# A change to a kernel

A Trainium2 kernel in Tile for eight cores. Each change is traced through the code before it is run; then its result is given, and at the end why.

## The inputs

From the reference program:

~~~python
kernel_name = 'mk_prb_d1_jaxref_r8_53a8ca'
_drawn_inputs = setup_float32
def setup_float32(seed: int=0):
    np.random.seed(seed)
    _w = jnp.asarray
    def _L0_attn_setup():
        import math
        import jax, jax.numpy as jnp
        import numpy as np
        B, T, C, H = (1, 512, 128, 16)
        HD = C // H
        def get_slopes(n):
            def pow2(n):
                start = 2 ** (-2 ** (-(math.log2(n) - 3)))
                return [start * start ** i for i in range(n)]
            if math.log2(n).is_integer():
                return pow2(n)
            cp2 = 2 ** math.floor(math.log2(n))
            return pow2(cp2) + get_slopes(2 * cp2)[0::2][:n - cp2]
        key = jax.random.key(0)
        ks = jax.random.split(key, 5)
        x = jax.random.normal(ks[0], (B, T, C), dtype=jnp.float32)
        mk = lambda k: 0.02 * jax.random.normal(k, (C, C), dtype=jnp.float32)
        return {'x': x, 'Wq': mk(ks[1]), 'bq': jnp.zeros((C,), jnp.float32), 'Wk': mk(ks[2]), 'bk': jnp.zeros((C,), jnp.float32), 'Wv': mk(ks[3]), 'bv': jnp.zeros((C,), jnp.float32), 'Wo': 0.02 / math.sqrt(24) * jax.random.normal(ks[4], (C, C), dtype=jnp.float32), 'bo': jnp.zeros((C,), jnp.float32)}
    _L0_attn_in = _L0_attn_setup()
    def _L0_ffn_setup():
        import jax, jax.numpy as jnp
        import numpy as np
        D_MODEL = 128
        HIDDEN = 512
        NUM_EXPERTS = 8
        TOP_K = 2
        DEPTH = 12
        DEPTH_SCALE = 1.0 / np.sqrt(DEPTH)
        key = jax.random.key(0)
        k_x, k_r, k_g, k_u, k_d = jax.random.split(key, 5)
        s_in = 1.0 / np.sqrt(D_MODEL)
        s_hid = 1.0 / np.sqrt(HIDDEN)
        return {'x': jax.random.normal(k_x, (2, 256, D_MODEL), dtype=jnp.float32), 'Wr': jax.random.normal(k_r, (D_MODEL, NUM_EXPERTS), dtype=jnp.float32) * s_in, 'Wg': jax.random.normal(k_g, (NUM_EXPERTS, D_MODEL, HIDDEN), dtype=jnp.float32) * s_in, 'Wu': jax.random.normal(k_u, (NUM_EXPERTS, D_MODEL, HIDDEN), dtype=jnp.float32) * s_in, 'Wd': jax.random.normal(k_d, (NUM_EXPERTS, HIDDEN, D_MODEL), dtype=jnp.float32) * s_hid}
    _L0_ffn_in = _L0_ffn_setup()
    _d = {'L0_attn_x': _L0_attn_in['x'], 'L0_attn_Wq': _L0_attn_in['Wq'], 'L0_attn_bq': _L0_attn_in['bq'], 'L0_attn_Wk': _L0_attn_in['Wk'], 'L0_attn_bk': _L0_attn_in['bk'], 'L0_attn_Wv': _L0_attn_in['Wv'], 'L0_attn_bv': _L0_attn_in['bv'], 'L0_attn_Wo': _L0_attn_in['Wo'], 'L0_attn_bo': _L0_attn_in['bo'], 'L0_ffn_Wr': _L0_ffn_in['Wr'], 'L0_ffn_Wg': _L0_ffn_in['Wg'], 'L0_ffn_Wu': _L0_ffn_in['Wu'], 'L0_ffn_Wd': _L0_ffn_in['Wd']}
    _x0 = _d['L0_attn_x']
    _d['L0_attn_x'] = jax.random.normal(jax.random.fold_in(jax.random.key(0), 1), (4, 1024, 128), dtype=_x0.dtype)
    del _x0
    return _d
def setup_float32(seed=0):
    import zlib
    import numpy as np
    out = dict(_drawn_inputs(seed))
    spreads = {'L0_attn_bq': (0.0, 0.8),
     'L0_attn_bk': (0.0, 0.8),
     'L0_attn_bv': (0.0, 0.8),
     'L0_attn_bo': (0.0, 0.1)}
    factors = {'L0_attn_Wq': 8.0, 'L0_attn_Wk': 8.0, 'L0_attn_Wv': 8.0, 'L0_attn_Wo': 8.0}
    for name, (base, spread) in spreads.items():
        noise = np.random.default_rng([zlib.crc32(name.encode()), seed]).standard_normal(out[name].shape)
        drawn = base * np.exp(spread * noise) if base else spread * noise
        out[name] = jnp.asarray(drawn.astype(out[name].dtype))
    for name, factor in factors.items():
        out[name] = (out[name] * factor).astype(out[name].dtype)
    return out
def setup_inputs():
    return {k: jnp.asarray(v).astype(jnp.bfloat16) for k, v in setup_float32(0).items()}
~~~

## The kernel

This version passes the check below. Lines that stand in the diff are not repeated here, as marked.

~~~python
import math
import ml_dtypes
import numpy as np
import concourse.bass as bass
from concourse import mybir
BF = mybir.dt.bfloat16
F32 = mybir.dt.float32
U32 = mybir.dt.uint32
AF = mybir.ActivationFunctionType
ALU = mybir.AluOpType
AX = mybir.AxisListType
NH = 16
HD = 8
SC = 1.0 / math.sqrt(8.0)
CAP = 192
HC = CAP // 2
NBF = ml_dtypes.bfloat16
def input_shard_spec():
    return {"L0_attn_x": (("core_a", "core_b"), None, None)}
def _f32cols(a):
    a = np.ascontiguousarray(a.astype(np.float32))
    return a.view(np.uint16).view(NBF)
def _consts():
    slopes = np.array([2.0 ** (-0.5 * (i + 1)) for i in range(NH)], np.float64) * math.sqrt(8.0)
    s_hi = slopes.astype(NBF)
    s_mid = (slopes - s_hi.astype(np.float64)).astype(NBF)
    cc = np.zeros((4, 1024 + 512 + 128 + 256), NBF)
    k = np.arange(1024)
    cc[0, 0:1024] = (k // 8) * 8 - 1024
    cc[1, 0:1024] = k % 8 + 1
    cc[2:4, 0:1024] = 1.0
    q = 2 * np.arange(512)
    cc[0, 1024:1536] = (q // 8) * 8 - 1024
    cc[1, 1024:1536] = q % 8 + 1
    cc[2:4, 1024:1536] = 1.0
    for h in range(8):
        cc[0, 1536 + 16 * h + 8 : 1536 + 16 * h + 10] = 1.0
        cc[1, 1536 + 16 * h + 10 : 1536 + 16 * h + 12] = 1.0
        cc[2, 1536 + 16 * h + 12 : 1536 + 16 * h + 14] = 1.0
        for g in range(2):
            o = 1664 + 128 * g + 16 * h
            a, b = s_hi[8 * g + h], s_mid[8 * g + h]
            cc[2, o + 8 : o + 12] = np.array([a, b, a, b])
            cc[0:2, o + 12] = -a
    st = np.zeros((128, 128 + 16 + CAP + 128 + 128), NBF)
    st[:, 0:128] = np.eye(128)
# ... lines 47 to 53 stand in the diff
    st[:, o + 128 : o + 256] = 1.0
    s2 = np.zeros((128, 8 + 8 + 32), np.float32)
    s2[:, 0:8] = np.arange(8)[None, :]
    s2[:, 8:16] = np.arange(8)[None, :] * CAP
    dyn = np.zeros((2, 128, 64 + 4), NBF)
    for hb in range(2):
        p = np.arange(128)[:, None]
        c = np.arange(64)[None, :]
        dyn[hb, :, 0:64] = np.where(p <= 2 * c + hb, 0.0, -30000.0)
        dyn[hb, :, 64:68] = _f32cols(np.tile(np.array([[1.0 - hb, float(hb)]]), (128, 1)))
    return cc, st, s2, dyn
def kernel(tc, ins, outs):
    nc = tc.nc
    x = ins["L0_attn_x"]
    out = outs[0]
    cc_np, st_np, s2_np, dyn_np = _consts()
    cc_d = nc.inline_tensor(cc_np, name="cc_const")
    st_d = nc.inline_tensor(st_np, name="st_const")
    s2_d = nc.inline_tensor(s2_np, name="s2_const")
    dyn_d = nc.inline_tensor(dyn_np, name="dyn_const")
    ydr = tc.dram_tile([8 * CAP, 128], BF, name="ydr")
    with (
        tc.sbuf_pool(name="cst", bufs=1) as cst,
        tc.sbuf_pool(name="wk", bufs=4) as wk,
# ... lines 78 to 115 stand in the diff
        wu = cst.tile([128, 8, 512], BF, name="wu")
# ... lines 117 to 123 stand in the diff
        uv = ins["L0_ffn_Wu"][:, :, :].rearrange("e p f -> p e f")
        dv = ins["L0_ffn_Wd"][:, :, :].rearrange("e (k p) c -> p e k c", p=128)
# ... lines 126 to 221 stand in the diff
        ixf = cst.tile([128, 4, 2], F32, name="ixf")
        oh = cst.tile([128, 4, 2, 8], F32, name="oh")
        sm = cst.tile([128, 4, 8], BF, name="sm")
        base = cst.tile([128, 4, 8], F32, name="base")
        posm = cst.tile([128, 4, 8], F32, name="posm")
        slot = cst.tile([128, 4, 2], F32, name="slot")
        sidx = cst.tile([128, 4, 2], U32, name="sidx")
        ww = cst.tile([128, 4, 2], F32, name="ww")
        xn_own = cst.tile([128, 4, 128], BF, name="xn_own")
        pm = cst.tile([128, 8, 4, CAP], BF, name="pm")
        xg = cst.tile([128, 8, CAP], BF, name="xg")
        yg = cst.tile([128, 4, 2, 128], BF, name="yg")
        ydv = ydr[:].rearrange("(e j p) c -> e p j c", j=2, p=HC)
        def route1():
            lg_ps = ps.tile([128, 4, 8], F32, name="lg_ps", tag="gu", bufs=3)
            for t in range(4):
                nc.tensor.matmul(lg_ps[:, t, :], xq[:, 128 * t : 128 * t + 128], wr[:], start=True, stop=True)
            nc.vector.tensor_copy(lg[:], lg_ps[:])
            for t in range(4):
                nc.vector.max(mx[:, t, :], lg[:, t, :])
            for t in range(4):
                nc.vector.max_index(ix[:, t, :], mx[:, t, :], lg[:, t, :])
            nc.vector.tensor_copy(ixf[:], ix[:, :, 0:2])
            i8b = iota8.rearrange("p (a b e) -> p a b e", a=1, b=1).broadcast_to([128, 4, 2, 8])
            ixb = ixf[:].rearrange("p t (k o) -> p t k o", o=1).broadcast_to([128, 4, 2, 8])
            nc.vector.tensor_tensor(oh[:], i8b, ixb, ALU.is_equal)
            nc.vector.tensor_tensor(sm[:], oh[:, :, 0, :], oh[:, :, 1, :], ALU.add)
            xo_ps = ps.tile([128, 4, 128], BF, name="xo_ps", tag="gu", bufs=3)
            for t in range(4):
                nc.tensor.transpose(xo_ps[:, t, :], xq[:, 128 * t : 128 * t + 128], ident)
            nc.vector.tensor_copy(xn_own[:], xo_ps[:])
        def route2():
            cum = ps.tile([128, 4, 8], F32, name="cum", tag="gu", bufs=3)
            for t in range(4):
                nc.tensor.matmul(cum[:, t, :], tri, sm[:, t, :], start=True, stop=(t == 0))
                for t2 in range(t):
                    nc.tensor.matmul(cum[:, t, :], ones, sm[:, t2, :], start=False, stop=(t2 == t - 1))
            nc.vector.scalar_tensor_tensor(posm[:], sm[:], -1024.0, cum[:], ALU.mult, ALU.add)
            nc.vector.tensor_scalar_add(posm[:], posm[:], 1024.0)
            ecb = ecap.rearrange("p (a e) -> p a e", a=1).broadcast_to([128, 4, 8])
            nc.vector.tensor_tensor(base[:], cum[:], ecb, ALU.add)
        def route3():
            bb = base[:].rearrange("p t (k e) -> p t k e", k=1).broadcast_to([128, 4, 2, 8])
            nc.vector.tensor_tensor(oh[:], oh[:], bb, ALU.mult)
            nc.vector.tensor_reduce(slot[:], oh[:], AX.X, ALU.add)
            nc.vector.tensor_scalar_min(slot[:], slot[:], float(8 * CAP - 1))
            nc.vector.tensor_copy(sidx[:], slot[:])
            dl = cst.tile([128, 4], F32, name="dl")
            nc.vector.tensor_tensor(dl[:], mx[:, :, 1], mx[:, :, 0], ALU.subtract)
            ex = cst.tile([128, 4], F32, name="ex")
            nc.scalar.activation(ex[:], dl[:], AF.Exp)
            dn = cst.tile([128, 4], F32, name="dn")
            nc.vector.tensor_scalar_add(dn[:], ex[:], 1.0)
            nc.vector.reciprocal(dn[:], dn[:])
            nc.vector.tensor_scalar_mul(ww[:, :, 0], dn[:], float(0.5 / math.sqrt(12.0)))
            nc.vector.tensor_tensor(ww[:, :, 1], ww[:, :, 0], ex[:], ALU.mult)
        def gather(e):
# ... lines 279 to 285 stand in the diff
            nc.vector.tensor_copy(xg[:, e : e + 2, :], gp[:])
        hs = {}
        def chunk(e, m):
            gu = ps.tile([128, 2, CAP], F32, name="gu", tag="gu", bufs=3)
            nc.tensor.matmul(gu[:, 0, :], wg[:, e, 128 * m : 128 * m + 128], xg[:, e, :], start=True, stop=True)
            nc.tensor.matmul(gu[:, 1, :], wu[:, e, 128 * m : 128 * m + 128], xg[:, e, :], start=True, stop=True)
            th = wk.tile([128, CAP], BF, name="th", tag="th", bufs=3)
            nc.scalar.activation(th[:], gu[:, 0, :], AF.Tanh, scale=0.5)
            sg = wk.tile([128, CAP], BF, name="sg", tag="sg", bufs=3)
            nc.vector.scalar_tensor_tensor(sg[:], th[:], 1.0, gu[:, 0, :], ALU.add, ALU.mult)
            hh = wk.tile([128, CAP], BF, name="hh", tag="hh", bufs=10)
            nc.vector.tensor_tensor(hh[:], sg[:], gu[:, 1, :], ALU.mult)
            hs[(e, m)] = hh
        def down(e):
            yp = ps.tile([HC, 2, 128], F32, name="yp", tag="gu", bufs=3)
            for j in range(2):
                for m in range(4):
                    nc.tensor.matmul(yp[:, j, :], hs[(e, m)][:, HC * j : HC * j + HC], wd[:, e, m, :], start=(m == 0), stop=(m == 3))
            ys = wk.tile([HC, 2, 128], BF, name="ys", tag="ys", bufs=3)
            nc.vector.tensor_copy(ys[:], yp[:])
            nc.sync.dma_start(out=ydv[e], in_=ys[:])
        mo = [None] * 4
        def combine(t):
            for k in range(2):
                nc.gpsimd.indirect_dma_start(out=yg[:, t, k, :], out_offset=None, in_=ydr[:, :], in_offset=bass.IndirectOffsetOnAxis(ap=sidx[:, t, k : k + 1], axis=0))
            a = cst.tile([128, 128], F32, name=f"mo{t}")
# ... lines 312 to 318 stand in the diff
                if m == 1 and e > 0:
                    moe.append(lambda e=e: down(e - 1))
# ... lines 321 to 328 stand in the diff
        evs = [cst.tile([128, 8, 128], BF, name=f"every{t}") for t in range(4)]
        fins = [cst.tile([128, 128], BF, name=f"fin{t}") for t in range(4)]
        ov = out.rearrange("b (t p two) c -> t p b (two c)", two=2, p=128)
        def send(t):
            with tc.collective(replica_groups=[list(range(8))], shared_outs=[evs[t][:]], sems=1) as c:
                (recv,) = c.sems
# ... lines 335 to 384 stand in the diff
                if t in fs and mo[t] is not None and t not in done:
                    done.append(t)
# ... lines 387 to 402 stand in the diff
~~~

## The check

Each version is built for the chip and then run in the instruction-level simulator with its race detector on. The run must end, and the outputs must be finite and agree with the reference within bounds. A version can fail by a data race, a semaphore race, a deadlock, NaN or inf, wrong values, a read of memory that it has not written, or a refusal by the build. The simulator fills memory that was never written with NaN and refuses most reads of bytes that still belong to an earlier tile. Tile gives a tile its slot at its first write; tiles of one tag take their slots in the order in which the code first writes them, while other ready work may be reordered; a deadlock over slots is found when the kernel is built.

## Change 1, to the kernel above

~~~diff
--- before.py
+++ after.py
@@ -47,7 +47,7 @@
     hm = np.zeros((128, 8))
     for h in range(8):
         hm[16 * h : 16 * h + 16, h] = 1.0
-    st[:, 128:144] = _f32cols(hm)
+    st[:, 128:136] = hm
     st[:, 144 : 144 + CAP] = np.arange(CAP)[None, :]
     o = 144 + CAP
     st[:, o : o + 128] = (np.arange(128)[:, None] < np.arange(128)[None, :]).astype(np.float32)
@@ -78,38 +78,49 @@
         tc.psum_pool(name="ps", bufs=1) as ps,
     ):
         nc.scalar.preload_act_table_set("natural_log_exp_and_others")
-        x_sb = cst.tile([128, 8, 128], BF, name="x_sb")
-        xv = x[0].rearrange("(p i) c -> p i c", i=8)
-        nc.sync.dma_start(out=x_sb[:, 0:4, :], in_=xv[:, 0:4, :])
-        nc.scalar.dma_start(out=x_sb[:, 4:8, :], in_=xv[:, 4:8, :])
+        x_sb = cst.tile([128, 2, 4, 128], BF, name="x_sb")
+        xv = x[0].rearrange("(a p i) c -> p a i c", a=2, i=4)
+        nc.sync.dma_start(out=x_sb[:, 0], in_=xv[:, 0])
+        nc.scalar.dma_start(out=x_sb[:, 1], in_=xv[:, 1])
+        wk_p = cst.tile([128, 2, 8, 16], BF, name="wk_p")
+        wq_p = cst.tile([128, 2, 2, 8, 16], BF, name="wq_p")
+        bpad = cst.tile([1, 2, 2, 8, 16], BF, name="bpad")
+        epsb = cst.tile([128, 1], F32, name="epsb")
+        va = [cst.tile([128, 4, 16, 10], BF, name=f"va{a}") for a in range(2)]
+        ph = [cst.tile([128, 16, 128], BF, name=f"ph{k}") for k in range(2)]
+        nc.vector.memset(epsb[:], 1e-5)
+        nc.vector.memset(bpad[:], 0.0)
+        nc.vector.memset(wk_p[:], 0.0)
+        nc.vector.memset(wq_p[:], 0.0)
+        for a in range(2):
+            nc.gpsimd.memset(va[a][:, :, :, 8:9], 1.0)
+        for k in range(2):
+            nc.vector.memset(ph[k][:, :, 0:64], 0.0)
         st = cst.tile([128, st_np.shape[1]], BF, name="st")
+        wqkv = cst.tile([128, 3, 128], BF, name="wqkv")
+        nc.scalar.dma_start(out=wqkv[:, 1, :], in_=ins["L0_attn_Wk"][:, :])
         nc.sync.dma_start(out=st[:], in_=st_d[:, :])
+        nc.scalar.dma_start(out=wqkv[:, 0, :], in_=ins["L0_attn_Wq"][:, :])
+        cc = cst.tile([4, cc_np.shape[1]], BF, name="cc")
+        nc.sync.dma_start(out=cc[:], in_=cc_d[:, :])
         ident = st[:, 0:128]
-        hm = st[:, 128:144].bitcast(F32)
+        hm = st[:, 128:136]
         iota = st[:, 144 : 144 + CAP]
         tri = st[:, 144 + CAP : 272 + CAP]
         ones = st[:, 272 + CAP : 400 + CAP]
+        one_row = st[0:1, 272 + CAP : 273 + CAP]
         pid = nc.gpsimd.partition_id()
         dyn = cst.tile([128, 68], BF, name="dyn")
         nc.gpsimd.dma_start(out=dyn[:], in_=dyn_d[bass.ds(pid % 2, 1), :, :].rearrange("o p f -> p (o f)"))
         cmask = dyn[:, 0:64]
         sel = dyn[:, 64:68].bitcast(F32)
-        xq_res = cst.tile([128, 4, 128], BF, name="xq_res")
-        x2 = x[0].rearrange("(t p two) c -> two p t c", two=2, p=128)
-        wqkv = cst.tile([128, 3, 128], BF, name="wqkv")
-        nc.scalar.dma_start(out=wqkv[:, 1, :], in_=ins["L0_attn_Wk"][:, :])
-        nc.scalar.dma_start(out=wqkv[:, 0, :], in_=ins["L0_attn_Wq"][:, :])
-        cc = cst.tile([4, cc_np.shape[1]], BF, name="cc")
-        nc.sync.dma_start(out=cc[:], in_=cc_d[:, :])
-        bpad = cst.tile([1, 2, 2, 8, 16], BF, name="bpad")
-        nc.gpsimd.memset(bpad[:], 0.0)
         for n, k in enumerate(("bq", "bk")):
             nc.sync.dma_start(out=bpad[:, n, :, :, 0:8], in_=ins["L0_attn_" + k][:].rearrange("(o g h d) -> o g h d", o=1, g=2, h=8), allow_slow_non_contiguous=True)
         nc.scalar.dma_start(out=wqkv[:, 2, :], in_=ins["L0_attn_Wv"][:, :])
         wr = cst.tile([128, 8], BF, name="wr")
-        nc.scalar.dma_start(out=wr[:], in_=ins["L0_ffn_Wr"][:, :])
+        nc.sync.dma_start(out=wr[:], in_=ins["L0_ffn_Wr"][:, :])
         s2 = cst.tile([128, s2_np.shape[1]], F32, name="s2")
-        nc.scalar.dma_start(out=s2[:], in_=s2_d[:, :])
+        nc.sync.dma_start(out=s2[:], in_=s2_d[:, :])
         iota8 = s2[:, 0:8]
         ecap = s2[:, 8:16]
         wg = cst.tile([128, 8, 512], BF, name="wg")
@@ -117,7 +128,8 @@
         wd = cst.tile([128, 8, 4, 128], BF, name="wd")
         bvr = cst.tile([1, 128], BF, name="bvr")
         nc.sync.dma_start(out=bvr[:], in_=ins["L0_attn_bv"][:].rearrange("(o c) -> o c", o=1))
-        nc.gpsimd.dma_start(out=xq_res[:], in_=x2[bass.ds(pid % 2, 1)].rearrange("o p t c -> (o p) t c"))
+        xq_res = cst.tile([128, 4, 128], BF, name="xq_res")
+        x2 = x[0].rearrange("(t p two) c -> two p t c", two=2, p=128)
         wo = cst.tile([128, 128], BF, name="wo")
         bo = cst.tile([128, 128], BF, name="bo")
         gv = ins["L0_ffn_Wg"][:, :, :].rearrange("e p f -> p e f")
@@ -126,96 +138,96 @@
         for e in range(0, 8, 2):
             nc.sync.dma_start(out=wg[:, e : e + 2, :], in_=gv[:, e : e + 2, :])
             nc.sync.dma_start(out=wu[:, e : e + 2, :], in_=uv[:, e : e + 2, :])
+            if e == 0:
+                nc.sync.dma_start(out=wo[:], in_=ins["L0_attn_Wo"][:, :])
             for ee in (e, e + 1):
                 nc.sync.dma_start(out=wd[:, ee], in_=dv[:, ee])
             if e == 0:
-                nc.sync.dma_start(out=wo[:], in_=ins["L0_attn_Wo"][:, :])
                 nc.sync.dma_start(out=bo[:], in_=ins["L0_attn_bo"][:].rearrange("(o c) -> o c", o=1).broadcast_to([128, 128]))
-        wk_p = cst.tile([128, 2, 8, 16], BF, name="wk_p")
-        wq_p = cst.tile([128, 2, 2, 8, 16], BF, name="wq_p")
-        nc.gpsimd.memset(wk_p[:], 0.0)
-        nc.gpsimd.memset(wq_p[:], 0.0)
-        epsb = cst.tile([128, 1], F32, name="epsb")
-        nc.gpsimd.memset(epsb[:], 1e-5)
-        va = cst.tile([128, 8, 16, 10], BF, name="va")
         nc.gpsimd.tensor_copy(wk_p[:, :, :, 0:8], wqkv[:, 1, :].rearrange("p (g h d) -> p g h d", g=2, h=8))
         for par in range(2):
             nc.gpsimd.tensor_scalar_mul(wq_p[:, par, :, :, 0:8], wqkv[:, 0, :].rearrange("p (g h d) -> p g h d", g=2, h=8), sel[:, par : par + 1])
-        nc.gpsimd.memset(va[:], 1.0)
-        ccf = cc[:]
-        kps = []
-        for g in range(2):
-            kp = ps.tile([128, 1024], F32, name="kp", tag="s", bufs=2)
+        nc.gpsimd.dma_start(out=xq_res[:], in_=x2[bass.ds(pid % 2, 1)].rearrange("o p t c -> (o p) t c"))
+        stats = cst.tile([128, 8, 6], F32, name="stats")
+        mv = [cst.tile([128, 4, 2], F32, name=f"mv{a}") for a in range(2)]
+        rstd = [cst.tile([128, 4], F32, name=f"rstd{a}") for a in range(2)]
+        lnv = [cst.tile([128, 4], F32, name=f"lnv{a}") for a in range(2)]
+        xn = cst.tile([128, 8, 128], BF, name="xn")
+        xT = [cst.tile([128, 512], BF, name=f"xT{a}") for a in range(2)]
+        kT = [cst.tile([128, 2, 512], BF, name=f"kT{a}") for a in range(2)]
+        qs = [cst.tile([128, 2, 256], BF, name=f"qs{a}") for a in range(2)]
+        qpad = [[cst.tile([128, 8, 128], BF, name=f"qpad{g}_{t}") for t in range(4)] for g in range(2)]
+        xq = cst.tile([128, 512], BF, name="xq")
+        xq0 = cst.tile([128, 512], BF, name="xq0")
+        kps, qps = [], []
+        def consts(a):
+            kp = ps.tile([128, 2, 512], F32, name="kp", tag="s", bufs=2)
             kps.append(kp)
-            for hf in range(2):
-                sl = slice(512 * hf, 512 * hf + 512)
-                nc.tensor.matmul(kp[:, sl], ccf[0:3, 1536:1664], ccf[0:3, sl], start=True, stop=False)
-                nc.tensor.matmul(kp[:, sl], bpad[:, 1, g].rearrange("o h d -> o (h d)"), ccf[0:1, 0:512] if False else st[0:1, 272 + CAP : 273 + CAP].broadcast_to([1, 512]), start=False, stop=False)
-        qps = []
-        for g in range(2):
-            qp = ps.tile([128, 512], F32, name="qp", tag="gu", bufs=3)
+            qp = ps.tile([128, 2, 256], F32, name="qp", tag="gu", bufs=3)
             qps.append(qp)
-            nc.tensor.matmul(qp[:], ccf[0:3, 1664 + 128 * g : 1792 + 128 * g], ccf[0:3, 1024:1536], start=True, stop=False)
-            nc.tensor.matmul(qp[:], bpad[:, 0, g].rearrange("o h d -> o (h d)"), st[0:1, 272 + CAP : 273 + CAP].broadcast_to([1, 512]), start=False, stop=False)
-        stats = cst.tile([128, 8, 6], F32, name="stats")
-        mean = cst.tile([128, 8], F32, name="mean")
-        md = cst.tile([128, 8], F32, name="md")
-        var = cst.tile([128, 8], F32, name="var")
-        rstd = cst.tile([128, 8], F32, name="rstd")
-        lnv = cst.tile([128, 8], F32, name="lnv")
-        xn = cst.tile([128, 8, 128], BF, name="xn")
-        xT_ps = ps.tile([128, 8, 128], BF, name="xT_ps", tag="o")
-        xT = cst.tile([128, 1024], BF, name="xT")
-        xTi = xT[:].rearrange("c (p i) -> c i p", i=8)
-        for i in range(8):
-            nc.vector.bn_stats(stats[:, i, :], x_sb[:, i, :])
-        nc.vector.tensor_tensor(mean[:], stats[:, :, 1], stats[:, :, 4], ALU.add)
-        nc.vector.tensor_tensor(md[:], stats[:, :, 1], stats[:, :, 4], ALU.subtract)
-        nc.vector.tensor_tensor(var[:], stats[:, :, 2], stats[:, :, 5], ALU.add)
-        nc.vector.tensor_tensor(md[:], md[:], md[:], ALU.mult)
-        nc.vector.scalar_tensor_tensor(var[:], md[:], 32.0, var[:], ALU.mult, ALU.add)
-        nc.scalar.activation(lnv[:], var[:], AF.Ln, bias=epsb[:], scale=1.0 / 128.0)
-        nc.scalar.activation(rstd[:], lnv[:], AF.Exp, scale=-0.5)
-        nc.scalar.preload_act_table_set("exp_and_others")
-        nc.vector.tensor_scalar_mul(mean[:], mean[:], 0.5)
-        for i in range(8):
-            nc.vector.tensor_scalar(xn[:, i, :], x_sb[:, i, :], mean[:, i : i + 1], rstd[:, i : i + 1], ALU.subtract, ALU.mult)
-            nc.tensor.transpose(xT_ps[:, i, :], xn[:, i, :], ident)
-        nc.scalar.copy(xTi[:, 0:4, :], xT_ps[:, 0:4, :])
-        nc.vector.tensor_copy(xTi[:, 4:8, :], xT_ps[:, 4:8, :])
-        ev = xT[:].rearrange("p (j two) -> p two j", two=2)
-        kT = cst.tile([128, 2, 1024], BF, name="kT")
-        qs = cst.tile([128, 2, 512], BF, name="qs")
-        qpad = [cst.tile([128, 8, 512], BF, name=f"qpad{g}") for g in range(2)]
-        for g in range(2):
-            for hf in range(2):
-                sl = slice(512 * hf, 512 * hf + 512)
-                nc.tensor.matmul(kps[g][:, sl], wk_p[:, g].rearrange("p h d -> p (h d)"), xT[:, sl], start=False, stop=True)
-            for par in range(2):
-                nc.tensor.matmul(qps[g][:], wq_p[:, par, g].rearrange("p h d -> p (h d)"), ev[:, par, :], start=False, stop=(par == 1))
-            nc.scalar.copy(kT[:, g, :], kps[g][:])
-            nc.vector.tensor_copy(qs[:, g, :], qps[g][:])
-            for h in range(8):
-                nc.vector.tensor_scalar_mul(qpad[g][:, h, :], qs[:, g, :], hm[:, h : h + 1])
-        for half in range(2):
+            for g in range(2):
+                nc.tensor.matmul(kp[:, g, :], cc[0:3, 1536:1664], cc[0:3, 512 * a : 512 * a + 512], start=True, stop=False, skip_group_check=True)
+                nc.tensor.matmul(kp[:, g, :], bpad[:, 1, g].rearrange("o h d -> o (h d)"), one_row.broadcast_to([1, 512]), start=False, stop=False, skip_group_check=True)
+            for g in range(2):
+                nc.tensor.matmul(qp[:, g, :], cc[0:3, 1664 + 128 * g : 1792 + 128 * g], cc[0:3, 1024 + 256 * a : 1280 + 256 * a], start=(g == 0), stop=False, skip_group_check=True)
+                nc.tensor.matmul(qp[:, g, :], bpad[:, 0, g].rearrange("o h d -> o (h d)"), one_row.broadcast_to([1, 256]), start=False, stop=False, skip_group_check=True)
+        last_exp = [None]
+        def norm(a):
+            for i in range(4):
+                nc.vector.bn_stats(stats[:, 4 * a + i, :], x_sb[:, a, i, :])
+            for i in range(4):
+                nc.vector.bn_aggr(mv[a][:, i, :], stats[:, 4 * a + i, :])
+            nc.scalar.activation(lnv[a][:], mv[a][:, :, 1], AF.Ln, bias=epsb[:])
+            last_exp[0] = nc.scalar.activation(rstd[a][:], lnv[a][:], AF.Exp, scale=-0.5)
+        def project(a):
+            xT_ps = ps.tile([128, 4, 128], BF, name="xT_ps", tag="o" if a == 0 else "gu", bufs=1 if a == 0 else 3)
+            for i in range(4):
+                nc.vector.tensor_scalar(xn[:, 4 * a + i, :], x_sb[:, a, i, :], mv[a][:, i, 0:1], rstd[a][:, i : i + 1], ALU.subtract, ALU.mult)
+                nc.tensor.transpose(xT_ps[:, i, :], xn[:, 4 * a + i, :], ident)
+            nc.vector.tensor_copy(xT[a][:].rearrange("c (p i) -> c i p", i=4), xT_ps[:])
+            ev = xT[a][:].rearrange("p (j two) -> p two j", two=2)
+            for g in range(2):
+                nc.tensor.matmul(kps[a][:, g, :], wk_p[:, g].rearrange("p h d -> p (h d)"), xT[a][:], start=False, stop=True, skip_group_check=True)
+                for par in range(2):
+                    nc.tensor.matmul(qps[a][:, g, :], wq_p[:, par, g].rearrange("p h d -> p (h d)"), ev[:, par, :], start=False, stop=(par == 1), skip_group_check=True)
+                nc.scalar.copy(kT[a][:, g, :], kps[a][:, g, :])
+                nc.vector.tensor_copy(qs[a][:, g, :], qps[a][:, g, :])
             vp = ps.tile([128, 4, 128], F32, name="vp", tag="gu", bufs=3)
             for i in range(4):
-                nc.tensor.matmul(vp[:, i, :], xT[:, 128 * (4 * half + i) : 128 * (4 * half + i) + 128], wqkv[:, 2, :], start=True, stop=True)
-            nc.scalar.copy(va[:, 4 * half : 4 * half + 4, :, 0:8], vp[:].rearrange("p i (h d) -> p i h d", d=8))
-        xq = cst.tile([128, 512], BF, name="xq")
-        xq0 = cst.tile([128, 512], BF, name="xq0")
-        nc.vector.tensor_scalar_mul(xq0[:], ev[:, 0, :], sel[:, 0:1])
-        nc.vector.scalar_tensor_tensor(xq[:], ev[:, 1, :], sel[:, 1:2], xq0[:], ALU.mult, ALU.add)
-        bvc_ps = ps.tile([128, 1], F32, name="bvc_ps", tag="gu", bufs=3)
+                nc.tensor.matmul(vp[:, i, :], xT[a][:, 128 * i : 128 * i + 128], wqkv[:, 2, :], start=True, stop=True)
+            nc.scalar.copy(va[a][:, :, :, 0:8], vp[:].rearrange("p i (h d) -> p i h d", d=8))
+        def pad(eng, g, t):
+            q = qs[t // 2][:, g, 128 * (t % 2) : 128 * (t % 2) + 128]
+            eng.tensor_tensor(qpad[g][t][:], q.rearrange("p (o q) -> p o q", o=1).broadcast_to([128, 8, 128]), hm.rearrange("p (h o) -> p h o", o=1).broadcast_to([128, 8, 128]), ALU.mult)
+        norm(0)
+        norm(1)
+        with tc.issue_after(last_exp[0].ins):
+            nc.scalar.preload_act_table_set("exp_and_others")
+        consts(0)
+        project(0)
+        for g in range(2):
+            pad(nc.vector, g, 0)
+        for g in range(2):
+            pad(nc.gpsimd, g, 1)
+        consts(1)
+        project(1)
+        for t in (3, 2):
+            for g in range(2):
+                pad(nc.gpsimd, g, t)
+        def own():
+            for a in range(2):
+                ev = xT[a][:].rearrange("p (j two) -> p two j", two=2)
+                sl = slice(256 * a, 256 * a + 256)
+                nc.vector.tensor_scalar_mul(xq0[:, sl], ev[:, 0, :], sel[:, 0:1])
+                nc.vector.scalar_tensor_tensor(xq[:, sl], ev[:, 1, :], sel[:, 1:2], xq0[:, sl], ALU.mult, ALU.add)
         bvc = cst.tile([128, 1], F32, name="bvc")
-        nc.tensor.matmul(bvc_ps[:], bvr[:], st[0:1, 272 + CAP : 273 + CAP], start=True, stop=True)
-        nc.vector.tensor_copy(bvc[:], bvc_ps[:])
         resid = cst.tile([128, 4, 128], F32, name="resid")
-        for t in range(4):
-            nc.gpsimd.tensor_tensor(resid[:, t, :], xq_res[:, t, :], bo[:], ALU.add)
-        ph = [cst.tile([128, 16, 128], BF, name=f"ph{k}") for k in range(2)]
-        for k in range(2):
-            nc.gpsimd.memset(ph[k][:], 0.0)
+        def misc():
+            bvc_ps = ps.tile([128, 1], F32, name="bvc_ps", tag="gu", bufs=3)
+            nc.tensor.matmul(bvc_ps[:], bvr[:], one_row, start=True, stop=True)
+            nc.vector.tensor_copy(bvc[:], bvc_ps[:])
+            for t in range(4):
+                nc.gpsimd.tensor_tensor(resid[:, t, :], xq_res[:, t, :], bo[:], ALU.add)
         lg = cst.tile([128, 4, 8], F32, name="lg")
         mx = cst.tile([128, 4, 8], F32, name="mx")
         ix = cst.tile([128, 4, 8], U32, name="ix")
@@ -279,7 +291,7 @@
             gp = ps.tile([128, 2, CAP], F32, name="gp", tag="gu", bufs=3)
             for ee in range(2):
                 for t in range(4):
-                    nc.vector.tensor_scalar(pm[:, e + ee, t, :], iota, posm[:, t, e + ee : e + ee + 1], None, ALU.is_equal)
+                    (nc.vector if e == 0 else nc.gpsimd).tensor_scalar(pm[:, e + ee, t, :], iota, posm[:, t, e + ee : e + ee + 1], None, ALU.is_equal)
             for ee in range(2):
                 for t in range(4):
                     nc.tensor.matmul(gp[:, ee, :], xn_own[:, t, :], pm[:, e + ee, t, :], start=(t == 0), stop=(t == 3))
@@ -312,7 +324,7 @@
             nc.vector.scalar_tensor_tensor(a[:], yg[:, t, 0, :], ww[:, t, 0:1], resid[:, t, :], ALU.mult, ALU.add)
             nc.vector.scalar_tensor_tensor(a[:], yg[:, t, 1, :], ww[:, t, 1:2], a[:], ALU.mult, ALU.add)
             mo[t] = a
-        moe = [route1, route2, lambda: gather(0), route3]
+        moe = [own, route1, route2, lambda: gather(0), route3]
         for e in range(8):
             for m in range(4):
                 moe.append(lambda e=e, m=m: chunk(e, m))
@@ -321,8 +333,7 @@
                 if m == 2 and e % 2 == 1 and e < 7:
                     moe.append(lambda e=e: gather(e + 1))
         moe.append(lambda: down(7))
-        order = [1, 3, 2, 0]
-        order = [1, 0, 3, 2]
+        order = [0, 1, 3, 2]
         for t in order:
             moe.append(lambda t=t: combine(t))
         fs = {}
@@ -335,50 +346,64 @@
                 c.remote_dma_broadcast_einops(evs[t][:], fins[t][:], remote_sem=recv, repeat="R p f -> S p R f")
                 c.wait_inc(recv, 16, acquire=[evs[t][:]])
             nc.sync.dma_start(out=ov[t], in_=evs[t][:].rearrange("p (b two) c -> p b (two c)", two=2))
-        def units():
-            for t in order:
-                o = ps.tile([128, 16, 9], F32, name="o", tag="o")
-                first = [True]
-                def pv(pt, h, i):
-                    nc.tensor.matmul(o[:, h, :], pt, va[:, i, h, 0:9], start=first[0], stop=True, skip_group_check=True)
-                    first[0] = False
-                ul = [("h", 2 * t + 1, None)] + [("d", 2 * t, g) for g in range(2)] + [("f", i, g) for i in range(2 * t) for g in range(2)]
-                for n, (kind, i, g) in enumerate(ul):
-                    s = ps.tile([128, 1024], F32, name="s", tag="s", bufs=2)
-                    if kind == "h":
-                        for gg in range(2):
-                            nc.tensor.matmul(s[:, 512 * gg : 512 * gg + 512], kT[:, gg, 128 * i : 128 * i + 128], qpad[gg][:, :, 128 * t + 64 : 128 * t + 128], start=True, stop=False)
-                            nc.tensor.matmul(s[:, 512 * gg : 512 * gg + 512], ident, cmask.rearrange("p (o c) -> p o c", o=1).broadcast_to([128, 8, 64]), start=False, stop=True)
-                        p = ph[t % 2]
-                        nc.scalar.activation(p[:, :, 64:128], s[:].rearrange("p (h q) -> p h q", h=16), AF.Exp, scale=SC)
-                        for h in range(16):
-                            pv(p[:, h, :], h, i)
-                    else:
-                        for hh in range(2):
-                            if kind == "d":
-                                nc.tensor.matmul(s[:].rearrange("p (h q) -> p h q", h=8)[:, 4 * hh : 4 * hh + 4, 0:64], ident, cmask.rearrange("p (o c) -> p o c", o=1).broadcast_to([128, 4, 64]), start=True, stop=False, skip_group_check=True)
-                            nc.tensor.matmul(s[:, 512 * hh : 512 * hh + 512], kT[:, g, 128 * i : 128 * i + 128], qpad[g][:, 4 * hh : 4 * hh + 4, 128 * t : 128 * t + 128], start=(kind == "f"), stop=True, skip_group_check=True)
-                        p = wk.tile([128, 8, 128], BF, name="p", tag="p", bufs=6)
-                        nc.scalar.activation(p[:], s[:].rearrange("p (h q) -> p h q", h=8), AF.Exp, scale=SC)
-                        for h in range(8):
-                            pv(p[:, h, :], 8 * g + h, i)
-                    yield
-                rec = wk.tile([128, 16, 1], F32, name="rec", tag="rec", bufs=2)
-                nc.vector.reciprocal(rec[:], o[:, :, 8:9])
-                on = wk.tile([128, 16, 8], BF, name="on", tag="on", bufs=2)
-                nc.vector.tensor_tensor(on[:], o[:, :, 0:8], rec[:].broadcast_to([128, 16, 8]), ALU.mult)
-                oT_ps = ps.tile([128, 128], BF, name="oT_ps", tag="gu", bufs=3)
-                nc.tensor.transpose(oT_ps[:], on[:].rearrange("p h d -> p (h d)"), ident)
-                oT = wk.tile([128, 128], BF, name="oT", tag="oT", bufs=2)
-                nc.vector.tensor_scalar_add(oT[:], oT_ps[:], bvc[:])
-                f_ps = ps.tile([128, 128], F32, name="f_ps", tag="gu", bufs=3)
-                nc.tensor.matmul(f_ps[:], oT[:], wo[:], start=True, stop=True)
-                if mo[t] is None:
-                    fs[t] = cst.tile([128, 128], F32, name=f"fs{t}")
-                    nc.vector.tensor_copy(fs[t][:], f_ps[:])
-                else:
-                    nc.vector.tensor_tensor(fins[t][:], f_ps[:], mo[t][:], ALU.add)
-                    send(t)
+        ul = []
+        for t in order:
+            us = [("d", 2 * t, g) for g in range(2)] + [("h", 2 * t + 1, None)] + [("f", i, g) for i in range(2 * t) for g in range(2)]
+            for n, u in enumerate(us):
+                ul.append((t, n == 0, n == len(us) - 1) + u)
+        cm = cmask.rearrange("p (o c) -> p o c", o=1)
+        st_s, st_p, st_o = {}, {}, {}
+        def emit_s(n):
+            t, first, last, kind, i, g = ul[n]
+            s = ps.tile([128, 1024], F32, name="s", tag="s", bufs=2)
+            st_s[n] = s
+            kc = slice(128 * (i % 4), 128 * (i % 4) + 128)
+            if kind == "h":
+                for gg in range(2):
+                    nc.tensor.matmul(s[:, 512 * gg : 512 * gg + 512], kT[i // 4][:, gg, kc], qpad[gg][t][:, :, 64:128], start=True, stop=False)
+                    nc.tensor.matmul(s[:, 512 * gg : 512 * gg + 512], ident, cm.broadcast_to([128, 8, 64]), start=False, stop=True)
+            else:
+                for hh in range(2):
+                    if kind == "d":
+                        nc.tensor.matmul(s[:].rearrange("p (h q) -> p h q", h=8)[:, 4 * hh : 4 * hh + 4, 0:64], ident, cm.broadcast_to([128, 4, 64]), start=True, stop=False, skip_group_check=True)
+                    nc.tensor.matmul(s[:, 512 * hh : 512 * hh + 512], kT[i // 4][:, g, kc], qpad[g][t][:, 4 * hh : 4 * hh + 4, :], start=(kind == "f"), stop=True, skip_group_check=True)
+        def emit_exp(n):
+            t, first, last, kind, i, g = ul[n]
+            s = st_s.pop(n)
+            if kind == "h":
+                p = ph[t % 2]
+                nc.scalar.activation(p[:, :, 64:128], s[:].rearrange("p (h q) -> p h q", h=16), AF.Exp, scale=SC)
+            else:
+                p = wk.tile([128, 8, 128], BF, name="p", tag="p", bufs=6)
+                nc.scalar.activation(p[:], s[:].rearrange("p (h q) -> p h q", h=8), AF.Exp, scale=SC)
+            st_p[n] = p
+        def emit_pv(n):
+            t, first, last, kind, i, g = ul[n]
+            if first:
+                st_o[t] = ps.tile([128, 16, 9], F32, name="o", tag="o")
+            o = st_o[t]
+            p = st_p.pop(n)
+            for h in range(16 if kind == "h" else 8):
+                hd = h if kind == "h" else 8 * g + h
+                nc.tensor.matmul(o[:, hd, :], p[:, h, :], va[i // 4][:, i % 4, hd, 0:9], start=(first and h == 0), stop=True, skip_group_check=True)
+        def finish(t):
+            o = st_o.pop(t)
+            rec = wk.tile([128, 16, 1], F32, name="rec", tag="rec", bufs=2)
+            nc.vector.reciprocal(rec[:], o[:, :, 8:9])
+            on = wk.tile([128, 16, 8], BF, name="on", tag="on", bufs=2)
+            nc.vector.tensor_tensor(on[:], o[:, :, 0:8], rec[:].broadcast_to([128, 16, 8]), ALU.mult)
+            oT_ps = ps.tile([128, 128], BF, name="oT_ps", tag="gu", bufs=3)
+            nc.tensor.transpose(oT_ps[:], on[:].rearrange("p h d -> p (h d)"), ident)
+            oT = wk.tile([128, 128], BF, name="oT", tag="oT", bufs=2)
+            nc.vector.tensor_scalar_add(oT[:], oT_ps[:], bvc[:])
+            f_ps = ps.tile([128, 128], F32, name="f_ps", tag="gu", bufs=3)
+            nc.tensor.matmul(f_ps[:], oT[:], wo[:], start=True, stop=True)
+            if mo[t] is None:
+                fs[t] = cst.tile([128, 128], F32, name=f"fs{t}")
+                nc.vector.tensor_copy(fs[t][:], f_ps[:])
+            else:
+                nc.vector.tensor_tensor(fins[t][:], f_ps[:], mo[t][:], ALU.add)
+                send(t)
         done = []
         def flush():
             for t in order:
@@ -387,16 +412,20 @@
                     nc.vector.tensor_tensor(fins[t][:], fs[t][:], mo[t][:], ALU.add)
                     send(t)
         mi = 0
-        un = 0
-        for _ in units():
-            un += 1
-            want = max(0, int((un) * len(moe) / 28.0 + 0.999))
+        n_units = len(ul)
+        emit_s(0)
+        emit_s(1)
+        misc()
+        for n in range(n_units):
+            emit_exp(n)
+            if n + 2 < n_units:
+                emit_s(n + 2)
+            want = int((n - 1) * len(moe) / 24.0)
             while mi < min(want, len(moe)):
                 moe[mi]()
                 mi += 1
                 flush()
-        while mi < len(moe):
-            moe[mi]()
-            mi += 1
-            flush()
-        flush()
+            emit_pv(n)
+            if ul[n][2]:
+                finish(ul[n][0])
+                flush()
~~~

### Trace

1. The hunks in order.
   - `_consts`: `st[:, 128:136] = hm` in BF; columns 136:144 stay zero.
   - Loading: `x_sb` becomes `[128, 2, 4, 128]`. Memsets move to vector, and `va`, `ph` are only partly filled. DMA queues and order change, and `hm` becomes a BF view.
   - `xq_res` loads later; `wo` loads earlier.
   - Projection: per half `a`, with `kp` (tag `s`), `qp` and `vp` (tag `gu`), `xT_ps` (tag `o`, then `gu`), `bn_aggr`, and `issue_after`. `qpad` is split by `(g, t)`; `own` and `misc` become functions.
   - `gather`: `pm` goes to gpsimd for `e > 0`.
   - `moe` gains `own`; `order` is `[0, 1, 3, 2]`.
   - Attention: split into `emit_s`, `emit_exp`, `emit_pv`, `finish`, with scores two units ahead. The loop has a new `want` and no closing drain.

2. Token layout. `"(a p i) c -> p a i c"` with a=2, i=4 gives token 512a+4p+i. Transpose i yields column p, and the copy through `"c (p i) -> c i p"` puts it at xT[a] column 4p+i, which is the token inside the half. Key block i is `kT[i // 4]` at 128*(i % 4): block 7 is half 1, columns 384:512, tokens 896..1023. `va[a][:, i]` uses `xT[a][:, 128 * i : 128 * i + 128]`, the same numbering. The key constants use `512 * a`, and the query constants `1024 + 256 * a : 1280 + 256 * a`, ending at 1536 for a=1. All agree.

3. Normalisation. The old code formed M2 sums plus 32*(difference of means)^2, then scaled by 1/128: a population variance over the even and odd halves. Is `bn_aggr` the same quantity? It combines that same six-value record into mean and variance, and the code reads index 0 as mean and 1 as variance. Ln then takes no 1/128 scale, and the mean takes no 0.5. Consistent. `mv` and `rstd` are both F32, so the two pointer scalars share a dtype, as the Trainium skill's VectorE page requires.

4. Table switch. Can `preload_act_table_set("exp_and_others")` pass in front of Ln? `issue_after(last_exp[0].ins)` holds it behind norm(1)'s Exp on ScalarE. norm(0)'s Ln and Exp are traced before norm(1)'s, though no edge to them is printed. The old text had no edge at all between its Exp and this preload, so the change only adds order. Whether the returned object carries `.ins` is not printed.

5. Unwritten bytes. `va` sets column 8 and the copy sets 0:8; PV reads `0:9`, so column 9 is never touched. `ph[:, :, 0:64]` is zeroed and Exp writes 64:128 before PV reads 0:128. `bpad`, `wk_p`, `wq_p` are fully zeroed, then get 0:8 of each 16. `hm` reads 128:136, all written. `one_row` lies in the ones region. `resid` needs `xq_res` and `bo`, both loaded before `misc()`. `xq` is written by `own`, first in `moe`, before `route1`. Each closes.

6. PSUM bits in `qp`. The two g halves are 256 F32 columns each, one 2 KiB bank together. Does g=1 without start accumulate stale data? g=0 uses `start=(g == 0)`, which clears the bits of the whole bank on the written quadrants. Its output then sets only columns 0:256, so g=1's first matmul finds clear bits and overwrites, the idiom the Trainium skill's PSUM page gives for disjoint columns. The bias and projection matmuls then accumulate. `kp[:, g, :]` is a whole bank per g, so start on both is safe.

7. Bank conflict in `project`. For g=0, vector copies `qps[a][:, 0, :]`, and g=1's matmuls write the same bank. Both belong to one tile, and Tile serialises a same-bank pair of two engines within a tensor. ScalarE's read of `kps[a][:, 0, :]` is in another bank from g=1's write. No unordered pair.

8. PSUM slots. Tag `s` is 2 x 4 KiB (4 banks), `gu` 3 banks, `o` 1 bank: 8 in all. First writes on `gu`: qp0, vp0, qp1, xT_ps1, vp1, bvc_ps. xT_ps1 can take the slot of qp0, whose last reader is the qs[0] copy in project(0); vp1 can take that of vp0, released by vp0's copy. Neither waits on anything later. On `s`: kp0, kp1, s0, s1; the kT[0] copies free a slot for s0 and the kT[1] copies one for s1, all emitted earlier. Exp(n), emitted just before `emit_s(n + 2)`, frees one for s(n+2). Tag `o`: xT_ps0, then o for each t, and `finish(t)` precedes the next t's first PV. No cycle.

9. Queries. `pad` takes `qs[t // 2][:, g, 128 * (t % 2) : ...]`, broadcasts it over 8 heads and multiplies by `hm` broadcast over 128 queries. Both inputs are SBUF starting at partition 0, so the quadrant warning about two-input VectorE work is not met; gpsimd reads no PSUM here. Output `[128, 8, 128]` matches. All eight `(g, t)` are made before `emit_s(0)`.

10. Attention units. t=0: d, d, h. t=1: 3+4 = 7. t=3: 15. t=2: 11. That is 36 units. The first PV is now "d", g=0, h=0 with start; it covers all 128 queries. Heads 1..7 and g=1's heads 8..15 hit clear columns and overwrite; "h" then adds over 16 heads, with zeros for queries 0:64. In "d", the mask matmul starts each bank over columns 0:64 of four heads, and the score matmul adds there and overwrites elsewhere. `ph[t % 2]` goes 0, 1, 1, 0; each rewrite follows the earlier t's PV in the text, so the reuse is tracked. `p` is consumed in the same trip against 6 buffers.

11. Does the loop drain `moe` without its old tail? Length: 5 + 32 chunks + 7 downs + 3 gathers + 1 + 4 combines = 52. n=0: int(-52/24) = -2, nothing runs. n=23: 47. n=24: 49, so combine(0) runs and flush sends 0; then finish(3) finds mo[3] None and stores fs[3]. n=25: 52, so combines 1, 3, 2 run and flush sends 1 and 3. n=35: finish(2) sees mo[2] and sends directly. Each t is sent once, with the same order on every core. `bvc` and `resid` come from `misc()` before the loop.

12. gpsimd `pm`. `tensor_scalar` with a BF input and an F32 pointer scalar is the operand form of `wq_p`'s existing gpsimd multiply; only `is_equal` is new. iota up to 191 is exact in BF. The output is SBUF and TensorE reads it afterwards. The Trainium skill does not say which compare operations gpsimd lacks, so a small build doubt remains.

13. Weighing. No data, slot or count fault appears. The riskiest new access is the shared-bank `qp` accumulation; it closes with `start=(g == 0)` plus same-tile bank ordering. Residual doubt sits with builder acceptance of `bn_aggr` on a `[128, 6]` slice, gpsimd `is_equal` and `.ins`. The forecast is a pass.

Verdict before the run: it passes the check (chance of passing: 82 in 100).

### Result

The version passed the check.

## Why change 1 passed

A near version read memory that it had not written, or went out of bounds:

~~~text
concourse.bass_interp.WorkerFailure: Worker process crashed during simulation: 1 (exit code 1), 2 (exit code 1), 3 (exit code 1), 4 (exit code 1), 5 (exit code 1), 6 (exit code 1), 7 (exit code 1), 8 (exit code 1)
Worker 1 raised RuntimeError: Attempt to read data for sbuf tensor bvc_299 (id: 52) accessed memory that's uninitialized
(The other workers' errors are in this exception's `raised`, and on stderr.)
~~~

From that version to this one:

~~~diff
--- before.py
+++ after.py
@@ -325,5 +325,5 @@
             nc.vector.scalar_tensor_tensor(a[:], yg[:, t, 1, :], ww[:, t, 1:2], a[:], ALU.mult, ALU.add)
             mo[t] = a
-        moe = [own, route1, misc, route2, lambda: gather(0), route3]
+        moe = [own, route1, route2, lambda: gather(0), route3]
         for e in range(8):
             for m in range(4):
@@ -416,4 +416,5 @@
         emit_s(0)
         emit_s(1)
+        misc()
         for n in range(n_units):
             emit_exp(n)
~~~

The easiest place to break was the new schedule. Small set-up steps are now Python functions, and a step protects its readers only if it is emitted before them.

`finish` reads `bvc` in `nc.vector.tensor_scalar_add(oT[:], oT_ps[:], bvc[:])`; the only write is in `misc`. For t=0 the units are d, d, h, so `finish(0)` is emitted at n=2. In this version `misc()` stands after `emit_s(1)`, before the loop, so the write comes first in the code and Tile can order the read behind it.

The near version kept `misc` as the third entry of a 53-entry `moe`. At n=2, `want = int((n - 1) * len(moe) / 24.0)` is int(2.21) = 2: only `own` and `route1` ran. `misc` came at n=3, where `want` is 4, after `finish(0)`. The message names exactly `bvc_299` as uninitialized.

The rule follows from the code and the message: a read emitted ahead of the only write has no earlier writer to wait for. The older passing kernel was protected by writing `bvc` in straight-line code ahead of `units()`.

The other new risks hold: `start=(g == 0)` clears the shared `qp` bank once, by the PSUM page, and all 52 entries are emitted by n=25.

The trace in hindsight. Step 11 decided it, with "`bvc` and `resid` come from `misc()` before the loop"; step 5 covers what `resid` needs. The step did not count that the first reader, `finish(0)`, is emitted at n=2, which is what makes the placement matter. Step 13 ranked the `qp` bank as riskiest; the near run shows the `bvc` write was at least as exposed. Recounted: 52 entries, 36 units, `want` of 47, 49 and 52 at n=23, 24 and 25, and each t sent once. No step that bears on the verdict is false. Step 1's "Memsets move to vector" is loose: `nc.gpsimd.memset(va[a][:, :, :, 8:9], 1.0)` stays on gpsimd, which changes nothing in step 5. The pass settles the builder doubts of steps 4, 12 and 13: `.ins`, gpsimd `is_equal` and `bn_aggr` on these slices are accepted by the build and simulator. A chip run is not run.

To carry over. When set-up code becomes a function or an entry of a paced list, compute the trip that emits its write and the trip that emits its first reader, using the pacing formula at the earliest trips.
